# A change to a kernel

A Trainium2 kernel in raw Bass. Each change is traced through the code before it is run; then its result is given, and at the end why.

## The inputs

From the reference program:

~~~python
kernel_name = 'mk_recurrent_d1_jaxref_r4_da2846'
_drawn_inputs = setup_inputs
def setup_inputs(seed: int=0):
    np.random.seed(seed)
    _w = jnp.asarray
    def _L0_attn_setup():
        import jax, jax.numpy as jnp
        import numpy as np
        D_IN = 512
        D_OUT = 512
        NUM_HEADS = 16
        HEAD_DIM = D_OUT // NUM_HEADS
        BLOCK_SIZE = 512
        BATCH = 4
        key = jax.random.key(seed)
        k_x, k_q, k_k, k_v, k_o = jax.random.split(key, 5)
        scale = 1.0 / np.sqrt(D_IN)
        return {'x': jax.random.normal(k_x, (BATCH, BLOCK_SIZE, D_IN), dtype=jnp.float32), 'Wq': jax.random.normal(k_q, (D_OUT, D_IN), dtype=jnp.float32) * scale, 'Wk': jax.random.normal(k_k, (D_OUT, D_IN), dtype=jnp.float32) * scale, 'Wv': jax.random.normal(k_v, (D_OUT, D_IN), dtype=jnp.float32) * scale, 'Wo': jax.random.normal(k_o, (D_OUT, D_OUT), dtype=jnp.float32) * scale}
    _L0_attn_in = _L0_attn_setup()
    def _L0_ffn_setup():
        import jax, jax.numpy as jnp
        import numpy as np
        B, S, D, H = (4, 512, 512, 2048)
        def fwht(x):
            orig_shape = x.shape
            n = orig_shape[-1]
            x = x.reshape(-1, n)
            h = 1
            while h < n:
                xb = x.reshape(-1, n // (2 * h), 2, h)
                a = xb[:, :, 0, :]
                b = xb[:, :, 1, :]
                x = jnp.stack([a + b, a - b], axis=2).reshape(-1, n)
                h *= 2
            scale = jnp.asarray(1.0 / np.sqrt(n), dtype=x.dtype)
            return (x * scale).reshape(orig_shape)
        key = jax.random.key(seed)
        kx, k1, k2, k3 = jax.random.split(key, 4)
        x = jax.random.normal(kx, (B, S, D), dtype=jnp.float32)
        W1 = jax.random.normal(k1, (H, D), dtype=jnp.float32) * (1.0 / np.sqrt(D))
        W2 = jax.random.normal(k2, (D, H), dtype=jnp.float32) * (1.0 / np.sqrt(H))
        W3 = jax.random.normal(k3, (H, D), dtype=jnp.float32) * (1.0 / np.sqrt(D))
        return {'x': x, 'W1': W1, 'W2': W2, 'W3': W3}
    _L0_ffn_in = _L0_ffn_setup()
    _d = {'L0_attn_x': _L0_attn_in['x'], 'L0_attn_Wq': _L0_attn_in['Wq'], 'L0_attn_Wk': _L0_attn_in['Wk'], 'L0_attn_Wv': _L0_attn_in['Wv'], 'L0_attn_Wo': _L0_attn_in['Wo'], 'L0_ffn_W1': _L0_ffn_in['W1'], 'L0_ffn_W2': _L0_ffn_in['W2'], 'L0_ffn_W3': _L0_ffn_in['W3']}
    _x0 = _d['L0_attn_x']
    _d['L0_attn_x'] = jax.random.normal(jax.random.fold_in(jax.random.key(seed), 1), (2, 1024, 512), dtype=_x0.dtype)
    del _x0
    return _d
def setup_inputs(seed=0):
    import zlib
    import numpy as np
    out = dict(_drawn_inputs(seed))
    spreads = {}
    factors = {}
    for name, (base, spread) in spreads.items():
        noise = np.random.default_rng([zlib.crc32(name.encode()), seed]).standard_normal(out[name].shape)
        drawn = base * np.exp(spread * noise) if base else spread * noise
        out[name] = jnp.asarray(drawn.astype(out[name].dtype))
    for name, factor in factors.items():
        out[name] = (out[name] * factor).astype(out[name].dtype)
    return out
~~~

## The kernel

This version passes the check below. Parts that the changes do not touch are left out, as marked.

~~~python
import concourse.bass as bass
from concourse import mybir
from contextlib import ExitStack
import itertools
F32 = mybir.dt.float32
F32R = mybir.dt.float32r
F16 = mybir.dt.float16
BF16 = mybir.dt.bfloat16
ALU = mybir.AluOpType
ACT = mybir.ActivationFunctionType
AX = mybir.AxisListType
P = 128
B, S, D = 2, 1024, 512
HID = 2048
NH, DH = 16, 32
KT = D // P
# ... lines 17 to 59 left out
SCALE_AT, HIGH_AT = [1, 2], [2, 3]
# ... lines 61 to 67 left out
GROUPS = 4
# ... lines 69 to 74 left out
X16_ORDER = [t for g in sorted(X16_AFTER) for t in X16_AFTER[g]]
SCAN_AFTER = {10: (1,), 13: (2, 3)}
SQUARES_AFTER = {8: (0,), 13: (1,)}
SQUARES_OF_V = {4: (2,), 5: (3,)}
SCAN_FIRST, SCAN_GROUP = 4, 2
SPLIT_WK_AFTER, ROOT_AFTER = 1, 2
BUSY_FIRST, BUSY_LAST = 42, 6
STATS_AT = [(0, 1), (1, 1)]
NORM_AT = [(1, 0), (2, 0)]
FFN_ALL = NH * GROUPS * GMM
def ffn_upto(g):
    even, last = SLOTS - NS, SLOTS + 2
    if g < even:
        return FFN_PRE + (g + 1) // NS * GROUPS * GMM + sum(FFN_SHARE[:(g + 1) % NS])
    done = FFN_PRE + even * GROUPS * GMM // NS
    return min(FFN_ALL, done + (FFN_ALL - done) * (g + 1 - even) // (last + 1 - even))
def ffn_slot(i):
    return next(g for g in range(-1, SLOTS + DRAIN) if ffn_upto(g) > i)
# ... lines 93 to 98 stand in the diff
    with ctx:
        def sb(name, shape, dt, stack=ctx):
            return stack.enter_context(nc.sbuf_tensor(name, shape, dt))
        def bank(name, banks=1):
            return ctx.enter_context(nc.psum_tensor(name, [P, banks, W], F32))
        def sem(name):
            return ctx.enter_context(nc.semaphore(name))
        ident = sb("ident", [P, P], F32)
        had_r = sb("had_r", [P, P], F32R)
        v_scale = sb("v_scale", [P, D], F32)
        v_unscale = sb("v_unscale", [P, KT], F32)
        causal = sb("causal", [P, S], BF16)
        ident_b = sb("ident_b", [P, P], BF16)
        with ExitStack() as r:
            wv_raw = sb("wv_raw", [P, KT, D], F32, r)
            wht_mid = sb("wht_mid", [P, JT, P], F32, r)
        ctx_nat = sb("ctx_nat", [P, NT, D], F32)
        w13 = sb("w13", [P, 2, D], F32)
# ... lines 117 to 132 left out
        wv_hi = sb("wv_hi", [P, KT, D], F16)
        wv_lo = sb("wv_lo", [P, KT, D], F16)
# ... lines 135 to 139 left out
        with ExitStack() as r:
            qk_st16 = [sb(f"qk16_st{i}", [P, 2, 2 * S], F16, r) for i in (1, 2)]
        wo_hi = sb("wo_hi", [P, KT, D], F32R)
        wo_lo = sb("wo_lo", [P, KT, D], F32R)
        with ExitStack() as r:
# ... lines 145 to 148 left out
            p_hi = [sb(f"p_hi{s}", [P, widths[s]], F16, r) for s in range(NS)]
            p_lo = [sb(f"p_lo{s}", [P, widths[s]], F16, r) for s in range(NS)]
            squares = sb("squares", [P, 2 * D], F16, r)
            sb("room_after_p", [P, 4 * KT * S - 2 * sum(widths) - 2 * D], F16, r)
            w13_hi0 = sb("w13_hi0", [P, 2, D], F16, r)
            w13_lo0 = sb("w13_lo0", [P, 2, D], F16, r)
            mx = [sb(f"mx{i}", [P, NT], F32, r) for i in range(2)]
            with ExitStack() as q:
                m16_hi = sb("m16_hi", [NT, 2 * P], F16, q)[:, 0:P]
                m16_lo = sb("m16_lo", [NT, 2 * P], F16, q)[:, 0:P]
# ... lines 159 to 161 left out
            with ExitStack() as q:
                qk16_lo3 = sb("qk16_lo3", [P, 2 * W], F16, q)
# ... lines 164 to 167 left out
            x16_hi = sb("x16_hi", [P, KT, S], F16, r)
            x16_lo = sb("x16_lo", [P, KT, S], F16, r)
            vparts = sb("vparts", [P, NT, NH, VC], F16, r)
            with ExitStack() as q:
                qk16_hi = [sb(f"qk16_hi{i}", [P, 2 * W], F16, q)[:, 0:W] for i in range(NB)]
                qk16_lo = [t[:, 0:W] for t in (*(sb(f"qk16_lo{i}", [P, 2 * W], F16, q) for i in range(NB - 1)), qk16_lo3)]
# ... lines 174 to 177 left out
            w13_hi = [w13_hi0, sb("w13_hi1", [P, 2, D], F16, r)]
            w13_lo = [w13_lo0, sb("w13_lo1", [P, 2, D], F16, r)]
# ... lines 180 to 184 left out
            with ExitStack() as q:
                qk_st16.insert(0, sb("qk16_st0", [P, 2, 2 * S], F16, q))
# ... lines 187 to 189 left out
        g_hi = [sb("g_hi0", [P, JT // 2, D], F16)]
        sb("room_after_g_hi0", [P, JT // 2, D], F16)
        g_lo = [sb("g_lo0", [P, JT // 2, D], F16)]
        sb("room_after_g_lo0", [P, JT // 2, D], F16)
        ct_hi = [sb(f"ct_hi{i}", [P, KT, P], F32R) for i in range(2)]
        ct_lo = [sb(f"ct_lo{i}", [P, KT, P], F32R) for i in range(2)]
        g_hi.append(sb("g_hi1", [P, JT // 2, D], F16))
        sb("room_after_g_hi1", [P, JT // 2, D], F16)
        g_lo.append(sb("g_lo1", [P, JT // 2, D], F16))
        sb("room_after_g_lo1", [P, JT // 2 * D - 2 * P], F16)
        h_hi = [sb(f"h_hi{i}", [P, JT // 2, P], F16) for i in range(2)]
        w2_hi = [sb(f"w2_hi{i}", [P, D], F32R)[:] for i in range(2)]
        w2_lo = [sb(f"w2_lo{i}", [P, D], F32R)[:] for i in range(2)]
        h_lo = [sb(f"h_lo{i}", [P, JT // 2, P], F16) for i in range(2)]
# ... lines 204 to 216 left out
        split_hi, split_lo = sem("split_hi"), sem("split_lo")
# ... lines 218 to 220 left out
            sem(n) for n in ("xn_done", "xt_ps", "xt_hi_done", "xt_lo_done"))
        proj_ps, proj_hi_done, proj_lo_done = (sem(n) for n in ("proj_ps", "proj_hi_done", "proj_lo_done"))
        wv_in, wv_abs, bound_ps, v_scale_step, unscale_ps, unscale_done = (
            sem(n) for n in ("wv_in", "wv_abs", "bound_ps", "v_scale_step", "unscale_ps", "unscale_done"))
        wv_scaled, wv_hi_done, wv_lo_done = sem("wv_scaled"), sem("wv_hi_done"), sem("wv_lo_done")
        wo_in, wo_hi_done, wo_lo_done = sem("wo_in"), sem("wo_hi_done"), sem("wo_lo_done")
        qk_stored = [sem(f"qk_stored{i}") for i in range(NB)]
        wht_loaded = [sem(f"wht_loaded{i}") for i in range(2)]
        wht_step, wht_stored = sem("wht_step"), sem("wht_stored")
        ones_ready, ssq_ready = sem("ones_ready"), sem("ssq_ready")
        stack_in = [sem(f"stack_in{i}") for i in range(3)]
        max_ps, max_done, mt_ps, m_hi_done, m_lo_done, m_in = (
            sem(n) for n in ("max_ps", "max_done", "mt_ps", "m_hi_done", "m_lo_done", "m_in"))
        scores_ps, exp_done, mask_done, p_hi_done, p_lo_done, pv_done = (
            sem(n) for n in ("scores_ps", "exp_done", "mask_done", "p_hi_done", "p_lo_done", "pv_done"))
        max_begun, mask_begun = sem("max_begun"), sem("mask_begun")
        o_copied, rden_done, sum_done, ctx_done = (
            sem(n) for n in ("o_copied", "rden_done", "sum_done", "ctx_done"))
# ... lines 239 to 244 stand in the diff
            sem(n) for n in ("ct_ps", "ct_hi_done", "ct_lo_done", "attn_ps", "attn_done"))
        w2_sum, w2_sum_ps, g_scale_step = sem("w2_sum"), sem("w2_sum_ps"), sem("g_scale_step")
        wqk_sum, wqk_sum_ps, qk_scale_step = sem("wqk_sum"), sem("wqk_sum_ps"), sem("qk_scale_step")
        had_ready, w2_hi_done, w2_lo_done = sem("had_ready"), sem("w2_hi_done"), sem("w2_lo_done")
        had_ps, g_hi_done, g_lo_done, g_stored = (
            sem(n) for n in ("had_ps", "g_hi_done", "g_lo_done", "g_stored"))
        g_in = [sem(f"g_in{i}") for i in range(2)]
        h_hi_done = [sem(f"h_hi_done{i}") for i in range(2)]
        h_lo_done = [sem(f"h_lo_done{i}") for i in range(2)]
        h_used = [sem(f"h_used{i}") for i in range(2)]
        silu_t, silu_s = sem("silu_t"), sem("silu_s")
        silu_a = [sem(f"silu_a{i}") for i in range(2)]
        x_again = [sem(f"x_again{i}") for i in range(2)]
        y_done = [sem(f"y_done{i}") for i in range(2)]
        y_stored = [sem(f"y_stored{i}") for i in range(2)]
        block = ctx.enter_context(nc.Block())
        NQ = 2 * KT
        def split_no(b, i):
            return b * NQ + i
        raw = [*stage, w13[:, 0, :], w13[:, 1, :]]
        def weights_loaded(b, i):
            return (b * len(range(i % 5, NQ, 5)) + i // 5 + 1) * 16
# ... lines 267 to 269 left out
        def after(e, s, count):
            if count > 0:
                e.wait_ge(s, count)
# ... lines 273 to 296 left out
        def scan_tile(t):
            if t < SCAN_FIRST:
                return (w13[:], stages[:, 0:2, :], wv_raw[:, 0:2, :], wv_raw[:, 2:4, :])[t]
# ... lines 300 to 302 left out
        def scale_steps(t):
            return 5 * next(n + 1 for n, tiles in enumerate(scan_groups) if t in tiles)
# ... lines 305 to 327 left out
        def load_stack(sp, n):
            for part, of in enumerate((slice(0, 3, 2), slice(0, 4, 3), slice(1, 3))):
                rows, heads = slice(part * DH, (part + 1) * DH), slice(n % NH * DH, (n % NH + 1) * DH)
# ... lines 331 to 345 left out
        for j in range(1, NH):
            for r, at in enumerate(max_slots(j)):
# ... lines 348 to 354 left out
        WO_PLAN = {SLOTS - NS + at: kt for kt, at in enumerate(WO_AT)}
        GROUP_PLAN = {}
        for j in range(NH):
            for c in range(NC):
                for m in range(2):
                    GROUP_PLAN.setdefault(ffn_slot((j * GROUPS + 2 * c + m + 1) * GMM - 1), []).append((j, c, m))
        @block.sync
        def _(sp):
            begin_at_one(sp, *y_stored)
            def load_weight(b, i):
                if i >= 5:
                    sp.wait_ge(split_lo, split_no(b, i) - 4)
# ... lines 367 to 393 left out
            def project(b):
                for i in range(5 if b == 0 else NQ - 1, NQ):
                    load_weight(b, i)
                if b > 0:
                    sp.wait_ge(silu_s, b * NT)
                sp.dma_start(wv_raw[:], wv.rearrange("(k p) d -> p k d", p=P)).then_inc(wv_in, 16)
                if b == 0:
                    load_slab(1)
                for g, (c, m, o) in enumerate(QK_GROUPS):
                    sp.wait_ge(proj_lo_done, b * NG + g + 1)
                    for part in range(2):
                        if b == 0:
                            sp.dma_start(qk_parts[2 * m + part, o * P:(o + 1) * P, c * W:(c + 1) * W].bitcast(F32),
                                         (qk_hi, qk_lo)[part][g % NB][:].bitcast(F32)).then_inc(qk_stored[g % NB], 16)
                        else:
                            sp.dma_start(qk_parts16[2 * m + part, o * P:(o + 1) * P, c * W:(c + 1) * W],
                                         (qk16_hi, qk16_lo)[part][g % NB][:]).then_inc(qk_stored[g % NB], 16)
                    if b == 0 and g in SLABS:
                        step, slab = SLABS[g]
                        step(slab)
                    if b == 0:
# ... lines 415 to 421 stand in the diff
                        if b > 0:
                            for i in range(2):
                                sp.wait_ge(y_stored[i], 1 + b * (NT // 2) * 16)
                        load_stack(sp, b * NH)
# ... lines 426 to 432 stand in the diff
                    sp.wait_ge(w13_sum, t)
                elif t == 1:
                    sp.wait_ge(split_lo, NQ)
                elif t == 2:
                    sp.wait_ge(wv_lo_done, KT)
# ... lines 438 to 447 stand in the diff
                    for row, part in ((STACK, m_hi), (STACK + 1, m_lo)):
                        sp.dma_start(q_st[0][n % 3][row:row + 1, :].rearrange("o (t p) -> o t p", p=P).bitcast(F32),
                                     part[:].bitcast(F32)).then_inc(m_in, 16)
                else:
                    for row, part in ((STACK, m16_hi), (STACK + 1, m16_lo)):
                        sp.dma_start(q_st[1][n % NH % 3][row:row + 1, :].rearrange("o (t p) -> o t p", p=P), part[:]
                                     ).then_inc(m_in, 16)
            def heads(b):
                n0 = b * NH
                for j in range(NH):
                    n = n0 + j
                    if j + 2 < NH:
                        after(sp, scores_ps, n * NS)
# ... lines 461 to 467 stand in the diff
                        store_slab(2)
# ... lines 469 to 475 stand in the diff
                                 ).then_inc(wo_in, 16)
                sp.wait_ge(p_lo_done, (n0 + NH) * NS)
                if b == 0:
                    sp.wait_ge(wht_stored, D // P * 16)
                    for a in range(3):
                        load_w2b(a)
                    sp.wait_ge(wo_lo_done, (b + 1) * KT)
                    for a in range(3, 5):
                        load_w2b(a)
            def load_w2b(a):
                sp.dma_start(raw[a % 5], w2b_dram[a]).then_inc(w2_in[a % 5], 16)
            def tail(b):
                if b == 0:
                    for a in range(0, JT, 2):
                        for i in range(a + 5, min(a + 7, JT)):
                            sp.wait_ge(w2_lo_done, i - 4)
                            load_w2b(i)
                        sp.wait_ge(g_lo_done, a + 2)
                        half, at = divmod(a, JT // 2)
                        for part, src in ((0, g_hi), (1, g_lo)):
                            sp.dma_start(g_dram[part, :, a:a + 2, :], src[half][:, at:at + 2, :]
                                         ).then_inc(g_stored, 16)
                else:
                    sp.wait_ge(g_stored, JT * 16)
                    sp.wait_ge(pv_done, B * NH * NS)
                    for half in range(2):
                        for part, dst in ((0, g_hi), (1, g_lo)):
                            sp.dma_start(dst[half][:], g_dram[part, :, half * (JT // 2):(half + 1) * (JT // 2), :]
# ... lines 504 to 519 left out
                if b + 1 < B:
                    for i in range(5, NQ - 1):
# ... lines 522 to 536 left out
        def _(pool):
# ... lines 538 to 548 left out
            def slab_step(s, st, half, part):
                if s == D // P - 1:
                    src, dst = (wht_in[1], wht_in[0]) if st % 2 == 0 else (wht_in[0], wht_in[1])
                elif s == 2 and st >= 2:
                    src, dst = (wht_in[0], wht_in[1]) if st % 2 == 0 else (wht_in[1], wht_in[0])
                else:
                    src, dst = (wht_in[s % 2], wht_mid) if st % 2 == 0 else (wht_mid, wht_in[s % 2])
                h = 1 << st
                sv = src[:].rearrange("p (g two h) d -> p g two (h d)", two=2, h=h)
                dv = dst[:].rearrange("p (g two h) d -> p g two (h d)", two=2, h=h)
# ... lines 559 to 571 left out
                if n > 1:
                    at = (slice(None), slice(part * n // 2, (part + 1) * n // 2))
                    o, a, c = dv[at][:, :, half, :], sv[at][:, :, 0, :], sv[at][:, :, 1, :]
                else:
                    at = slice(part * h * P // 2, (part + 1) * h * P // 2)
                    o, a, c = dv[:, :, half, at], sv[:, :, 0, at], sv[:, :, 1, at]
                pool.tensor_tensor(o, a, c, ALU.subtract if half else ALU.add).then_inc(wht_step, 1)
            def transform_slab(s, stages=4):
                for st in range(stages):
                    for half in range(2):
                        for part in range(2):
                            slab_step(s, st, half, part)
# ... lines 584 to 589 left out
            def w13_low(n, piece):
                pool.wait_ge(w13_hi_done, 2 * n + piece // 2 + 1)
                at = (slice(None), piece // 2, slice(piece % 2 * (D // 2), (piece % 2 + 1) * (D // 2)))
                pool.wait_ge(w13_scaled, 2 * n + piece // 2 + 1)
                pool.tensor_tensor(w13_lo[n % 2][at], w13[at], w13_hi[n % 2][at], ALU.subtract
                                   ).then_inc(w13_lo_done, 1)
            def combine(n, c):
                pool.wait_ge(o_copied, n * NC + c + 1)
                pool.tensor_tensor(o_sb[c][:, :, 0:DH], o_sb[c][:, :, 0:DH], o_sb[c][:, :, DH:2 * DH], ALU.add
                                   ).then_inc(sum_done, 1)
                pool.wait_ge(rden_done, n * NC + c + 1)
                pool.wait_ge(sum_done, n * NC + c + 1)
                j = n % NH
                pool.tensor_tensor(ctx_nat[:, c * TPC:(c + 1) * TPC, j * DH:(j + 1) * DH], o_sb[c][:, :, 0:DH],
                                   rden[c][:].unsqueeze(2).broadcast_to([P, TPC, DH]), ALU.mult
                                   ).then_inc(ctx_done, 1)
            late = iter([(st, half, part) for st in range(2, 4) for half in range(2) for part in range(2)])
            def late_steps(count):
                for st, half, part in itertools.islice(late, count):
                    slab_step(2, st, half, part)
            def heads(b):
                for j in range(NH):
                    n = b * NH + j
                    for s in range(TPC):
# ... lines 614 to 620 stand in the diff
                    if n < 2:
                        late_steps(1)
                    mask(n * NS + 2 * TPC)
                    combine(n, 0)
                    for s in range(2 * TPC + 1, NS):
                        mask(n * NS + s)
                        if n < LAST_SLAB_AT - 1 and s >= NS - 2:
                            late_steps(1)
                        of = j - LAST_SLAB_AT
                        if b == 0 and 0 <= of < 8 and s >= NS - 2:
                            slab_step(D // P - 1, of // 2, of % 2, s - NS + 2)
                combine(b * NH + NH - 1, 1)
            for b in range(B):
                if b > 0:
                    pool.wait_ge(h_used[1], 1 + b * NT)
                pool.memset(vparts[:, :, :, 2 * DH:VN], 1.0).then_inc(ones_ready, 1)
                if b == 0:
                    pool.memset(ones_r[:].bitcast(F32), 1.0).then_inc(ones_ready, 1)
                    pool.memset(w13_ssq[:], 0.0).then_inc(ssq_ready, 1)
                    pool.memset(w2_ssq[:], 0.0).then_inc(ssq_ready, 1)
                    pool.memset(qk_ssq[:], 0.0).then_inc(ssq_ready, 1)
# ... lines 642 to 650 stand in the diff
        @block.scalar
        def _(act):
            def split_weight(b, i):
                act.wait_ge(weight_in[i % 5], weights_loaded(b, i))
                act.activation(w_hi[i // KT][:, i % KT, :], raw[i % 5], ACT.Copy).then_inc(split_hi, 1)
            def split_wv(b, kt):
                act.wait_ge(wv_scaled, b * KT + kt + 1)
                act.activation(wv_hi[:, kt, :], wv_raw[:, kt, :], ACT.Copy, scale=WV_TOP).then_inc(wv_hi_done, 1)
            def root(b, half):
                c = slice(half * TPC, (half + 1) * TPC)
                act.wait_ge(var_done, 2 * b + half + 1)
                act.activation(std[:, c], var[:, c], ACT.Sqrt).then_inc(sqrt_done, 1)
            def xt(b, t):
                act.wait_ge(xt_ps, b * NT + t + 1)
                if b > 0 and t == 0:
                    act.wait_ge(h_used[0], 1 + b * NT)
                act.activation(xt_hi[:, :, t * P:(t + 1) * P], xt_bank(t).rearrange("p (k c) -> p k c", k=KT),
                               ACT.Copy).then_inc(xt_hi_done, 1)
# ... lines 669 to 672 left out
            def project(b):
# ... lines 674 to 691 left out
                for g in range(NQK):
# ... lines 693 to 697 left out
                        root(b, 1)
                    for t in XT_AFTER.get(g, ()):
                        xt(b, t)
                    if g - 1 in WV_AT:
                        for kt in WV_AT[g - 1]:
                            split_wv(b, kt)
                    for t in X16_AFTER.get(g, ()):
                        x16(b, t)
                    if b == 0:
                        for t in SQUARES_AFTER.get(g, ()):
                            w13_squares(t)
                        for slab, piece in W2_SQUARES.get(g, ()):
                            w2_squares(slab, piece)
                if b == 0:
                    act.wait_ge(had_in, 16)
                    act.activation(had_r[:], had[:], ACT.Copy).then_inc(had_ready, 1)
                for t in range(NT):
                    g = NQK + t
# ... lines 716 to 726 stand in the diff
                        for slab, piece in W2_SQUARES_OF_V.get(t, ()):
                            w2_squares(slab, piece)
                        if t in QK_SQUARES_OF_V:
                            for piece in range(2):
                                wqk_squares(QK_SQUARES_OF_V[t], piece)
                    if t == MT_BEFORE - 1:
                        maxima_hi(b * NH)
            def wqk_squares(m, piece):
                act.wait_ge(ssq_ready, 3)
                after(act, wqk_sum, 2 * m + piece)
                act.activation(squares[:], w_hi[m][:, 2 * piece:2 * piece + 2, :].rearrange("p k d -> p (k d)").bitcast(F32),
# ... lines 738 to 745 stand in the diff
                c, k = STEPS[q % NS]
                need, end = score_cols(c, k)
                start = score_start(q // NS, need, end)
                act.wait_ge(scores_ps, q + 1)
                after(act, p_lo_done, q - NE + 1)
                act.activation(expd[q % NE][:, 0:end - need], SB[q % 2][:, 0, need - start:end - start],
                               ACT.Exp, scale=1.0 if q < NH * NS else qk_back[:, 0:1]).then_inc(exp_done, 1)
            def probs_hi(q):
                n, s = divmod(q, NS)
                need, end = score_cols(*STEPS[s])
                act.wait_ge(exp_done, q + 1)
                if diagonal(s) is not None:
                    act.wait_ge(mask_done, masks_before(n, s) + 1)
                after(act, pv_done, q - NS + 1)
                act.activation(p_hi[s][:], expd[q % NE][:, 0:end - need], ACT.Copy
                               ).then_inc(p_hi_done, 1)
            def copy_o(n, c):
                act.wait_ge(pv_done, n * NS + (NS if c else TPC))
                after(act, ctx_done, (n - 1) * NC + c + 1)
                act.activation(o_sb[c][:], O[:, 0, 0:TPC * VN].rearrange("p (t v) -> p t v", v=VN), ACT.Copy
                               ).then_inc(o_copied, 1)
            def tanh(n, c):
                act.wait_ge(ffn_ps, n * GROUPS + 2 * c + 1)
# ... lines 769 to 772 left out
                after(act, w13_scale_step, scale_steps(n) if n < NH else 0)
                act.activation(hidden_part(n, c), F[0][:], ACT.Tanh, scale=w13_half[:, n % NH:n % NH + 1]).then_inc(tanh_done, 1)
            def w13_squares(n):
                if n == 0:
                    act.wait_ge(w13_in, 16)
# ... lines 778 to 780 left out
                act.activation(scan_tile(n) if n else w13_hi[0][:], scan_tile(n), ACT.Square,
                               accum_out=w13_ssq[:, n:n + 1]).then_inc(w13_sum, 1)
            def w2_squares(slab, piece):
                column = w2_squares_done(slab - 1) + piece
                act.wait_ge(ssq_ready, 2)
                if slab == 0 and piece == 0:
                    act.wait_ge(x16_lo_done, x16_no(0, 5))
                if column:
                    act.wait_ge(w2_sum, column)
                if slab < 3:
                    act.wait_ge(wht_step, (slab + 1) * 16)
                else:
                    act.wait_ge(wht_loaded[1], 32)
                v = wht_in[slab % 2][:].rearrange("p a d -> p (a d)")
                if slab < 2:
                    act.activation(SB[1][:, 0, :], v[:, piece * W:(piece + 1) * W], ACT.Square,
                                   accum_out=w2_ssq[:, column:column + 1]).then_inc(w2_sum, 1)
                else:
                    act.activation(squares[:], v[:, piece * 2 * D:(piece + 1) * 2 * D], ACT.Square,
                                   scale=1.0 if slab == 2 else 4.0,
# ... lines 801 to 806 stand in the diff
                act.wait_ge(mt_ps, n + 1)
                if n - 1 in SUM_PLAN:
                    act.wait_ge(w13_sum_ps, SUM_PLAN[n - 1] + 1)
                if n - 1 == W2_SUM_AT:
                    act.wait_ge(w2_sum_ps, 1)
                if n - 1 == W2_SUM_AT:
                    act.wait_ge(wqk_sum_ps, 1)
                after(act, m_in, n * 32)
                if n < NH:
                    act.activation(m_hi[:], X[0:NT, 0, 0:P], ACT.Copy, scale=-1.0).then_inc(m_hi_done, 1)
                else:
                    act.activation(m16_hi[:], X[0:NT, 0, 0:P], ACT.Copy, scale=-1.0 / M_TOP).then_inc(m_hi_done, 1)
            def heads(b):
                n0 = b * NH
                act.preload_act_table(ACT.Exp)
                act.wait_ge(split_lo, split_no(b, NQ))
                for i in range(NB):
                    act.wait_ge(qk_stored[i], (b + 1) * (NQK // NB) * QK_STORES)
                for g in range(SLOTS + DRAIN):
                    j, s = divmod(g, NS)
                    if s == COPY_AT[0] and j < NH:
                        copy_o(n0 + j, 0)
                    if s == COPY_AT[1] and j > 0:
                        copy_o(n0 + j - 1, 1)
                    if g < SLOTS:
                        exp(n0 * NS + g)
                    if 1 <= g <= SLOTS:
                        probs_hi(n0 * NS + g - 1)
                    for jf, c, m in GROUP_PLAN.get(g - 1, []):
                        if m == 0:
                            tanh(n0 + jf, c)
                    if b == 0 and s == SQUARES_AT and j + SCAN_FIRST < NH:
                        w13_squares(j + SCAN_FIRST)
# ... lines 840 to 848 stand in the diff
                    if 0 <= g - SLOTS - CT_AT - 1 < 2:
                        ct_high(b, g - SLOTS - CT_AT - 1)
            def ct_high(b, t):
                act.wait_ge(ct_ps, b * NT + t + 1)
                if t >= 2:
                    act.wait_ge(attn_ps, b * NT + t - 1)
                act.activation(ct_hi[t % 2][:], ct_bank(t).rearrange("p (k c) -> p k c", k=KT),
                               ACT.Copy).then_inc(ct_hi_done, 1)
            def tail(b):
                def hidden_hi(t, halves=(0, 1)):
                    for i in halves:
                        act.wait_ge(h_used[i], 1 + t + b * NT)
                        act.activation(h_hi[i][:], hidden[:, i * (JT // 2):(i + 1) * (JT // 2), bass.ds(t * P, P)],
                                       ACT.Copy).then_inc(h_hi_done[i], 1)
                def w2_high(a):
                    act.wait_ge(w2_in[a % 5], (a // 5 + 1) * 16)
                    if a >= 2:
                        act.wait_ge(had_ps, a - 1)
# ... lines 867 to 918 left out
        def _(dve):
            begin_at_one(dve, *silu_a)
            def split_weight(b, i):
                dve.wait_ge(split_hi, split_no(b, i) + 1)
                hi, lo = w_hi[i // KT], w_lo[i // KT]
                dve.tensor_tensor(lo[:, i % KT, :], raw[i % 5], hi[:, i % KT, :].bitcast(F32),
                                  ALU.subtract).then_inc(split_lo, 1)
# ... lines 926 to 952 left out
            def statistics(b, half):
                for t in range(half * TPC, (half + 1) * TPC):
                    for i, (first, _) in enumerate(X_PARTS):
# ... lines 956 to 988 left out
            def scale_of_w13(n):
# ... lines 990 to 992 left out
                dve.tensor_scalar(power, w13_sum_bank(n).bitcast(mybir.dt.int32), 1, 0x7F800000,
                                  ALU.logical_shift_right, ALU.bitwise_and).then_inc(w13_scale_step, 1)
                dve.wait_ge(w13_scale_step, 5 * n + 1)
                dve.tensor_scalar(scale, power, 0x7F800000, 0, ALU.bitwise_xor, ALU.bitwise_or
                                  ).then_inc(w13_scale_step, 1)
                dve.tensor_scalar(w13_half[at], w13_pow[at], 2.0 ** 49 / X_TOP, None, ALU.mult
                                  ).then_inc(w13_scale_step, 1)
                dve.scalar_tensor_tensor(w13_unscale[at], w13_pow[at], 2.0 ** 100 / X_TOP ** 2, w13_pow[at], ALU.mult,
                                         ALU.mult).then_inc(w13_scale_step, 1)
                dve.wait_ge(w13_scale_step, 5 * n + 2)
                dve.tensor_scalar(w13_scale[at], w13_scale[at], 2.0 ** -51, 2.0 ** 76, ALU.mult, ALU.min
                                  ).then_inc(w13_scale_step, 1)
            def scale_of_g():
# ... lines 1006 to 1008 left out
                dve.wait_ge(w13_scale_step, scale_steps(JT - 1))
# ... lines 1010 to 1139 left out
            def split_wo(b, kt):
# ... lines 1141 to 1143 left out
                dve.tensor_scalar(wo_hi[:, kt, :], w13[:, kt % 2, :], v_unscale[:, kt:kt + 1], None, ALU.mult
                                  ).then_inc(wo_hi_done, 1)
                dve.wait_ge(wo_hi_done, b * KT + kt + 1)
                dve.scalar_tensor_tensor(wo_lo[:, kt, :], w13[:, kt % 2, :], v_unscale[:, kt:kt + 1],
                                         wo_hi[:, kt, :].bitcast(F32), ALU.mult, ALU.subtract
                                         ).then_inc(wo_lo_done, 1)
# ... lines 1150 to 1156 left out
            def hide(n, c):
                dve.wait_ge(gate_done, n * NC + c + 1)
                dve.wait_ge(ffn_ps, n * GROUPS + 2 * c + 2)
                dve.scalar_tensor_tensor(hidden_part(n, c), hidden_part(n, c), H_BACK, F[1][:], ALU.mult, ALU.mult
                                         ).then_inc(hidden_done, 1)
            def heads(b):
                n0 = b * NH
                for g in range(SLOTS + DRAIN):
                    j, s = divmod(g, NS)
                    for jm, r in MAX_PLAN.get(g - 1, []):
                        maxima(n0 + jm, r)
                    if 1 <= g <= SLOTS:
                        probs_lo(n0 * NS + g - 1)
                    if s == COPY_AT[0] and j < NH:
                        denominators(n0 + j, 0)
                    if s == COPY_AT[1] and j > 0:
                        denominators(n0 + j - 1, 1)
                    for jf, c, m in GROUP_PLAN.get(g - 1, []):
                        if m == 0:
                            gate(n0 + jf, c)
                        else:
                            hide(n0 + jf, c)
                    if g - 1 in WO_PLAN:
                        split_wo(b, WO_PLAN[g - 1])
                    if g - 1 in MT_PLAN:
                        maxima_lo(n0 + MT_PLAN[g - 1])
# ... lines 1183 to 1262 left out
        def _(pe):
# ... lines 1264 to 1279 left out
            def project(b):
                def first_groups():
                    def products(g, p):
                        r = QK_GROUPS[g][2]
                        w, v = (w_hi, w_hi, w_lo)[p][0], (xt_hi, xt_lo, xt_hi)[p]
                        for kt in range(KT):
                            if g == 0 and p == 0:
                                pe.wait_ge(split_hi, split_no(b, kt) + 1)
                            if g == 0 and p == 2:
                                pe.wait_ge(split_lo, split_no(b, kt) + 1)
# ... lines 1290 to 1302 left out
                def group(g):
# ... lines 1304 to 1308 left out
                    if g < NQK:
                        c, m, r = QK_GROUPS[g]
                        pe.wait_ge(xt_lo_done, b * NT + (c + 1) * TPC)
                        pe.wait_ge(split_lo, split_no(b, (m + 1) * KT))
# ... lines 1313 to 1380 left out
            def maxima(n, r):
# ... lines 1382 to 1384 left out
                if r == 1:
                    after(pe, m_lo_done, n)
                else:
                    after(pe, max_done, n * NT + r - 1)
                if r == 1 and n == 0:
                    pe.wait_ge(w13_scale_step, 1)
                if r == 1 and n - 2 in SUM_PLAN:
                    pe.wait_ge(w13_scale_step, 5 * SUM_PLAN[n - 2] + 1)
# ... lines 1393 to 1406 left out
            def scores(q):
# ... lines 1408 to 1413 left out
                after(pe, exp_done, q - 1)
                pe.matmul(SB[q % 2][:, 0, 0:end - start], k_st[n // NH][n % NH % 3][0:STACK + 2, k * P:(k + 1) * P],
                          q_st[n // NH][n % NH % 3][0:STACK + 2, start:end], start=True, stop=True).then_inc(scores_ps, 1)
            def context(q):
# ... lines 1418 to 1420 left out
                if s == 0 and n % NH == 0:
                    pe.wait_ge(proj_lo_done, (n // NH + 1) * NG)
                if k == 0:
                    after(pe, o_copied, n * NC + c)
                pe.wait_ge(p_lo_done, q + 1)
                v = vparts[:, k, n % NH, 0:VN]
                for t in range(need // P, end // P):
                    at = t * P - need
                    first = (t - c * TPC) * VN
                    pe.matmul(O[:, 0, first:first + VN], p_hi[s][:, at:at + P], v, start=k == 0 and t == c * TPC, stop=False,
                              skip_group_check=True)
                    mm = pe.matmul(O[:, 0, first + DH:first + VN], p_lo[s][:, at:at + P], v[:, DH:VN], start=False,
                                   stop=t == k,
                                   skip_group_check=True)
                mm.then_inc(pv_done, 1)
            def ffn(n, first, end):
                for i in range(first, end):
                    g, k = divmod(i, GMM)
# ... lines 1439 to 1445 stand in the diff
                        after(pe, hidden_done if m else gate_done, n * NC + c)
                    w = (w13_hi, w13_hi, w13_lo)[p][n % 2][:, m, kt * P:(kt + 1) * P]
                    v = (x16_hi, x16_lo, x16_hi)[p][:, kt, c * W:(c + 1) * W]
                    mm = pe.matmul(F[m][:, 0, :], w, v, start=k == 0, stop=k == GMM - 1)
                    if k == GMM - 1:
                        mm.then_inc(ffn_ps, 1)
            def heads(b):
                n0 = b * NH
                pe.wait_ge(ones_ready, 4 * (b + 1) + 1)
                pe.wait_ge(proj_lo_done, (b + 1) * NG - 2)
                def some_ffn(at, upto):
                    while at < upto:
                        j, i = divmod(at, GROUPS * GMM)
                        end = min(GROUPS * GMM, i + upto - at)
                        ffn(n0 + j, i, end)
                        at += end - i
                for g in range(SLOTS + DRAIN):
                    if g < SLOTS - 2 and g % 2 == 0:
                        scores(n0 * NS + g)
                        scores(n0 * NS + g + 1)
                    elif SLOTS - 2 <= g < SLOTS:
                        scores(n0 * NS + g)
# ... lines 1468 to 1470 left out
                    for jm, r in MAX_PLAN.get(g, []):
                        maxima(n0 + jm, r)
                    for first, end in CTX_PLAN.get(g, []):
                        for q in range(first, end):
                            context(n0 * NS + q)
                    if g in MT_PLAN:
                        transpose_maxima(n0 + MT_PLAN[g])
# ... lines 1478 to 1482 left out
                    if g == SLOTS + CT_AT:
                        pe.wait_ge(ctx_done, (n0 + NH - 1) * NC + 1)
                        pe.wait_ge(max_done, (n0 + NH) * NT)
                        pe.wait_ge(m_lo_done, n0 + NH)
# ... lines 1487 to 1499 left out
            def tail(b):
# ... lines 1501 to 1511 left out
                def attention_out(t):
                    if t == 0:
                        pe.wait_ge(wo_lo_done, (b + 1) * KT)
# ... lines 1515 to 1565 left out
def kernel(L0_attn_x, L0_attn_Wq, L0_attn_Wk, L0_attn_Wv, L0_attn_Wo, L0_ffn_W1, L0_ffn_W2, L0_ffn_W3):
# ... lines 1567 to 1575 left out
    arrays = {
# ... lines 1577 to 1581 left out
        "w1w3": np.ascontiguousarray(np.stack([tiles(L0_ffn_W1), tiles(L0_ffn_W3)], axis=2)),
# ... lines 1583 to 1586 left out
    args = [nc.dram_tensor(n, a.shape, mybir.dt.from_np(a.dtype), kind="ExternalInput").ap()
            for n, a in arrays.items()]
    out = nc.dram_tensor("out", (B, S, D), F32, kind="ExternalOutput").ap()
# ... lines 1590 to 1592 left out
~~~

## The check

Each version is built for the chip and then run in the instruction-level simulator with its race detector on. The run must end, and the outputs must be finite and agree with the reference within bounds. A version can fail by a data race, a semaphore race, a deadlock, NaN or inf, wrong values, a read of memory that it has not written, or a refusal by the build. The simulator fills memory that was never written with NaN and refuses most reads of bytes that still belong to an earlier tile.

## Change 1, to the kernel above

~~~diff
--- before.py
+++ after.py
@@ -93,6 +93,7 @@
 def build(nc, x, wq, wk, wv, wo, w1w3, w2, hadamard, out):
     qk_parts = nc.dram_tensor("qk_parts", [4, D, S], F32R, kind="Internal").ap()
     qk_parts16 = nc.dram_tensor("qk_parts16", [4, D, S], F16, kind="Internal").ap()
+    w13_parts = nc.dram_tensor("w13_parts", [NH, 2, P, 2, D], F16, kind="Internal").ap()
     w2b_dram = nc.dram_tensor("w2_butterflied", [JT, P, D], F32, kind="Internal").ap()
     g_dram = nc.dram_tensor("w2_transformed", [2, P, JT, D], F16, kind="Internal").ap()
     ctx = ExitStack()
@@ -239,6 +240,7 @@
         x16_hi_done, x16_lo_done = sem("x16_hi_done"), sem("x16_lo_done")
         w13_scaled, w13_sum, w13_sum_ps, w13_scale_step, scan_in = sem("w13_scaled"), sem("w13_sum"), sem("w13_sum_ps"), sem("w13_scale_step"), [sem(f"scan_in{i}") for i in range(3)]
         w13_in, w13_hi_done, w13_lo_done = sem("w13_in"), sem("w13_hi_done"), sem("w13_lo_done")
+        w13_stored, w13_back = sem("w13_stored"), [sem(f"w13_back{i}") for i in range(2)]
         ffn_ps, tanh_done, gate_done, hidden_done = (
             sem(n) for n in ("ffn_ps", "tanh_done", "gate_done", "hidden_done"))
         ct_ps, ct_hi_done, ct_lo_done, attn_ps, attn_done = (
@@ -415,7 +417,7 @@
                         for t in SCAN_AFTER.get(g, ()):
                             scan_w13(t)
                     if g == KT:
-                        load_w13(b * NH)
+                        (load_w13, reload_w13)[b](b * NH)
                     if g == FIRST_STACK:
                         for i in range(NB):
                             sp.wait_ge(qk_stored[i], (b * (NQK // NB) + (FIRST_HEAD_GROUP - i) // NB + 1) * QK_STORES)
@@ -426,7 +428,9 @@
                         load_stack(sp, b * NH + 1)
                 for i in range(NB):
                     sp.wait_ge(qk_stored[i], (b + 1) * (NQK // NB) * QK_STORES)
-                load_w13(b * NH + 1)
+                (load_w13, reload_w13)[b](b * NH + 1)
+                if b == 0:
+                    store_w13(0)
                 store_maxima(b * NH)
             def scan_w13(t):
                 if t > SCAN_FIRST:
@@ -438,10 +442,18 @@
                 sp.dma_start(scan_tile(t), w1w3[t]).then_inc(scan_in[t % 3], 16)
             def load_w13(n):
                 after(sp, w13_lo_done, 4 * n)
-                after(sp, wo_lo_done, n // NH * KT)
-                if n % NH == 0:
-                    sp.wait_ge(split_lo, split_no(n // NH, 5))
-                sp.dma_start(w13[:], w1w3[n % NH]).then_inc(w13_in, 16)
+                if n == 0:
+                    sp.wait_ge(split_lo, split_no(0, 5))
+                sp.dma_start(w13[:], w1w3[n]).then_inc(w13_in, 16)
+            def store_w13(n):
+                for part, src in enumerate((w13_hi, w13_lo)):
+                    sp.dma_start(w13_parts[n, part], src[n % 2][:]).then_inc(w13_stored, 16)
+            def reload_w13(n):
+                if n == NH:
+                    sp.wait_ge(w13_stored, NH * 32)
+                after(sp, ffn_ps, (n - 1) * GROUPS)
+                for part, dst in enumerate((w13_hi, w13_lo)):
+                    sp.dma_start(dst[n % 2][:], w13_parts[n % NH, part]).then_inc(w13_back[n % 2], 16)
             def store_maxima(n):
                 sp.wait_ge(m_lo_done, n + 1)
                 if n < NH:
@@ -461,7 +473,11 @@
                         load_stack(sp, n + 2)
                         if b == 0 and j + SCAN_FIRST < NH:
                             scan_w13(j + SCAN_FIRST)
-                        load_w13(n + 2)
+                        if b == 0:
+                            load_w13(n + 2)
+                            store_w13(n + 1)
+                    if b > 0 and 1 <= j < NH - 1:
+                        reload_w13(n + 1)
                     if j + 1 < NH:
                         store_maxima(n + 1)
                     if b == 0 and j == LAST_SLAB_AT - 1:
@@ -469,7 +485,11 @@
                         load_slab(3)
                     if b == 0 and j == LAST_SLAB_AT + 8:
                         store_slab(D // P - 1)
-                sp.wait_ge(w13_lo_done, 4 * (n0 + NH))
+                if b == 0:
+                    sp.wait_ge(w13_lo_done, 4 * NH)
+                    store_w13(NH - 1)
+                else:
+                    sp.wait_ge(split_lo, split_no(b, NQ))
                 for half in range(2):
                     after(sp, wo_lo_done, b * KT + 2 * half if half else 0)
                     sp.dma_start(w13[:], wo[half * 2 * P:(half + 1) * 2 * P, :].rearrange("(k p) d -> p k d", p=P)
@@ -614,7 +634,7 @@
                         mask(n * NS + s)
                     if j > 0:
                         combine(n - 1, 1)
-                    if j + 1 < NH:
+                    if b == 0 and j + 1 < NH:
                         for piece in range(4):
                             pool.wait_ge(exp_done, n * NS + 4 + piece)
                             w13_low(n + 1, piece)
@@ -642,9 +662,9 @@
                     pool.wait_ge(xn_done, NT)
                     transform_slab(0)
                     transform_slab(1)
-                for piece in range(4):
-                    w13_low(b * NH, piece)
                 if b == 0:
+                    for piece in range(4):
+                        w13_low(0, piece)
                     transform_slab(2, 2)
                 heads(b)
             end_phase(pool, 1)
@@ -716,11 +736,11 @@
                     act.wait_ge(proj_ps, b * NG + g + 1)
                     act.activation(vparts[:, t, :, DH:2 * DH], group_bank(g).rearrange("p (h d) -> p h d", h=NH),
                                    ACT.Copy, scale=V_BACK).then_inc(proj_hi_done, 1)
-                    if t == 1:
+                    if b == 0 and t == 1:
                         for m in range(2):
-                            scale_w13(b * NH, m)
+                            scale_w13(0, m)
                         for m in range(2):
-                            w13_high(b * NH, m)
+                            w13_high(0, m)
                     if b == 0:
                         for tile in SQUARES_OF_V.get(t, ()):
                             w13_squares(tile)
@@ -738,8 +758,7 @@
                                ACT.Square, accum_out=qk_ssq[:, 2 * m + piece:2 * m + piece + 1]).then_inc(wqk_sum, 1)
             def scale_w13(n, m):
                 act.wait_ge(w13_in, (n + 1) * 16)
-                if n < NH:
-                    act.wait_ge(w13_scale_step, scale_steps(n))
+                act.wait_ge(w13_scale_step, scale_steps(n))
                 act.activation(w13[:, m, :], w13[:, m, :], ACT.Copy, scale=w13_scale[:, n % NH:n % NH + 1]
                                ).then_inc(w13_scaled, 1)
             def exp(q):
@@ -801,6 +820,7 @@
                                    accum_out=w2_ssq[:, column:column + 1]).then_inc(w2_sum, 1)
             def w13_high(n, m):
                 after(act, ffn_ps, (n - 1) * GROUPS)
+                after(act, w13_stored, (n - 1) * 32)
                 act.wait_ge(w13_scaled, 2 * n + m + 1)
                 act.activation(w13_hi[n % 2][:, m, :], w13[:, m, :], ACT.Copy).then_inc(w13_hi_done, 1)
             def maxima_hi(n):
@@ -840,9 +860,9 @@
                     if b == 0 and (j, s) in W2_SQUARES_OF_HEAD:
                         w2_squares(*W2_SQUARES_OF_HEAD[j, s])
                     for m in range(2):
-                        if s == SCALE_AT[m] and j + 1 < NH:
+                        if b == 0 and s == SCALE_AT[m] and j + 1 < NH:
                             scale_w13(n0 + j + 1, m)
-                        if s == HIGH_AT[m] and j + 1 < NH:
+                        if b == 0 and s == HIGH_AT[m] and j + 1 < NH:
                             w13_high(n0 + j + 1, m)
                     if g - 1 in MT_PLAN:
                         maxima_hi(n0 + MT_PLAN[g - 1])
@@ -1439,7 +1459,10 @@
                     c, m = divmod(g, 2)
                     kt, p = divmod(k, 3)
                     if i == 0:
-                        pe.wait_ge(w13_lo_done, 4 * (n + 1))
+                        if n < NH:
+                            pe.wait_ge(w13_lo_done, 4 * (n + 1))
+                        else:
+                            pe.wait_ge(w13_back[n % 2], (n - NH) // 2 * 32 + 32)
                     if g == 1 and k == 0 and n % NH == 0:
                         pe.wait_ge(proj_lo_done, (n // NH + 1) * NG)
                     if k == 0:
~~~

### Trace

1. Hunks in order.
- DRAM tensor `w13_parts` [16, 2, 128, 2, 512] F16.
- New semaphores `w13_stored` (one) and `w13_back` (two).
- SP at `g == KT`: `load_w13` for b=0, `reload_w13` for b=1.
- SP at the end of `project`: the same choice for head 1, plus `store_w13(0)` in b=0.
- `load_w13` loses its second-batch waits; `store_w13` and `reload_w13` are new.
- SP `heads`: `load_w13(n + 2)` then `store_w13(n + 1)` in b=0, `reload_w13(n + 1)` in b=1.
- SP before the load of `wo`: `w13_lo_done` and the last store in b=0, a `split_lo` wait in b=1.
- Pool: `w13_low` only for b=0, in two places.
- Act: `scale_w13` and `w13_high` only for b=0, in two places; the `n < NH` guard goes.
- Act `w13_high` gains `after(act, w13_stored, (n - 1) * 32)`.
- PE `ffn`: in the second batch the wait is on `w13_back[n % 2]`.

2. Shapes and legality. `store_w13` copies `w13_hi[n % 2][:]`, [128, 2, 512] F16, into `w13_parts[n, part]`, [128, 2, 512] F16. The reload has equal shapes the other way. There is no cast, so issue from SP is legal; the source and destination are SBUF and DRAM, and the last dimension is contiguous with 512 elements. The DRAM tensor holds 16·2·128·1024 F16 values and takes no SBUF. This closes.

3. Coverage of `w13_parts`. `store_w13(0)` runs at the end of `project(0)`. In `heads(0)`, j=0 stores 1, j=7 stores 8, and j=13 (the last with `j + 2 < NH`) stores 14. After the loop `store_w13(NH - 1)` stores 15. That is 16 heads, 32 DMAs, 512 increments. `reload_w13(16)` waits `NH * 32` = 512, the total of all stores, so every byte read back was written. The total can only be met by all of them, and SP issues the later reloads after that wait. This closes.

4. Does a store read finished parts? `store_w13(0)` follows `load_w13(1)`, whose `after(sp, w13_lo_done, 4)` means all four pieces of head 0. For j=0, `load_w13(2)` waits 8, which covers head 1, and `store_w13(1)` follows. For j=13, `load_w13(15)` waits 60, which covers head 14. `w13_low` itself waits `w13_hi_done`, so the high parts are also done. The last store waits 64. The source is complete in each case.

5. Does the reload keep its slots ordered? `reload_w13(16)` waits `ffn_ps` 60, heads 0 to 14, so slot 0 has no reader left. `reload_w13(17)` waits 64, head 15, slot 1. In `heads(1)`, j=1 gives n=17 and `reload_w13(18)` waits 68, head 16; j=14 gives n=30 and `reload_w13(31)` waits 120, heads to 29. Heads 18 to 31 are all reloaded.
PE waits for head 16 `w13_back[0]` ≥ 32, head 17 `w13_back[1]` ≥ 32, head 18 `w13_back[0]` ≥ 64, head 31 `w13_back[1]` ≥ 7·32+32 = 256. The reload of head 18 is issued only after head 16's products, which began after `w13_back[0]` reached 32. Each of these two semaphores therefore has only one reload's pair in flight. This is clean.

6. Is the slot memory free in the second batch at `g == KT`? `w13_hi0` follows `room_after_p` in a stack some of whose overlay peers are in the omitted lines. In b=0 Act writes `w13_hi[0][:]` in `w13_squares(0)` at group 8, within the QK groups. The reload in b=1 is at group 4, and whether a peer is still read there cannot be settled from the printed lines. `w13_hi1` comes after a nested stack that holds `qk16_hi`; the reload of head 17 follows the full `qk_stored` waits. Nothing here is held against the change.

7. Removed waits for `w13` in batch two. The load of `wo` now waits `split_lo` `split_no(1, NQ)`, since `raw` includes two halves of `w13` as weight staging. In b=1 no `load_w13` writes it, so `w13_lo_done` has nothing to protect. In b=0 the wait 4·16 is kept. This closes.

8. `w13_stored` in the first batch. The waits are in `w13_high(n, m)`: `after(act, w13_stored, (n - 1) * 32)`. For n=2 the value is 32 and should mean that `store_w13(0)` has read slot 0. Which increments can be pending at that moment?
- SP at the end of `project(0)`: `load_w13(1)`, then `store_w13(0)`, +16 and +16.
- SP in `heads(0)`, j=0: `load_w13(2)` waits `w13_lo_done` ≥ 8, then immediately `store_w13(1)`, +16 and +16 on the same semaphore.
- Act: `w13_high(2, m)` at j=1, after `scale_w13(2, m)`, which waits `w13_in` ≥ 48, the landing of `load_w13(2)`.

9. Does anything make `store_w13(1)` wait for `store_w13(0)` to complete? `w13_lo_done` ≥ 8 comes from Pool's `w13_low(1)`, which needs `w13_hi_done` for head 1. Act's `w13_high(1, m)` has count (1-1)·32 = 0, and `after` emits nothing for 0. The printed SP waits between are `w13_lo_done` and the `m_lo_done` in `store_maxima(0)`; none names `w13_stored`. So both stores can be in flight together, four DMAs on one semaphore.

10. Could a wait of another engine close it? The first possible wait for `w13_stored` is this same `w13_high(2, 0)`. The data it waits for was loaded by `load_w13(2)`, issued just ahead of `store_w13(1)`. So SP normally has `store_w13(1)` issued before or while Act waits, and no wait makes SP hold it until Act has passed. Since nothing else printed waits on store 0, the order is open both ways.

11. Does one SP queue give an order? The Trainium skill's DMA page says completion is not FIFO per issuing engine, and that two DMAs in flight on one semaphore can fill each other's counts; it asks for one semaphore per in-flight slot. Hence 32 can be reached with the high part of store 0 and the high part of store 1, while the low part of store 0 is still reading. Pool's `w13_low(2)` would then overwrite `w13_lo[0]` during that read.

12. Middle and last trips. n=8: the wait is 224 = stores 0 to 6, while `store_w13(7)` was issued at j=6 after only `w13_lo_done` ≥ 32. The chain to `w13_high(7)` proves 192, stores 0 to 5, so stores 6 and 7 can overlap. n=15: the wait is 448, stores 0 to 13, with store 14 issued at j=13 behind `w13_lo_done` ≥ 60; stores 13 and 14 overlap. The fault repeats in every trip from n=2.

13. Comparison with `w13_in`, also single: `load_w13(n)` waits `w13_lo_done` 4n, which already implies that load n-1 arrived, so one load is in flight. `m_in` likewise: the next pair follows `m_lo_done`, behind Act's wait on the earlier pair. `w13_stored` has no such link.

14. Deadlock: `w13_high(2)` needs store 0, which needs `w13_lo_done` 4, which is produced ahead of `heads(0)`. `reload_w13(17)` needs the FFN of head 15, done in `heads(0)` or its drain. No cycle shows.

15. Weighing. The ambiguous wait at `w13_stored` ≥ 32 is met first and depends on the program's ordering, not on a rare value. The possible overwrite of a slot still being stored is its consequence and would be the second reading. The overlay question of step 6 stays open and weaker. The forecast is a semaphore race: increments of `store_w13(1)` can meet the wait meant for `store_w13(0)`.

Verdict before the run: it fails with a semaphore race (chance of passing: 10 in 100).

### Result

The version passed the check. It also gave the right result on a Trainium2 chip.

## Why change 1 passed

A near version deadlocked:

~~~text
DeadlockException: Deadlock detected!
simulate(): machine quiescent with 10 timeline(s) still parked — deadlock:
  Core 0: SP is stuck at I-464 (EventSemaphore, just before kernel.py:456): w13_stored (Sem188) is 480 and must be >= 512. Everything found on this core that adds to it has run; SP I-338 (DMACopy, kernel.py:450) is the last in program order.
  Core 0: ACT is stuck at I-4451 (Activation, kernel.py:702): qk_stored1 (Sem146) is 160 and must be >= 192. SP I-468 (DMACopy, kernel.py:411) would add 16, but comes 3 instructions after I-464, where SP is stuck; 5 more instructions would add to it.
[cut]
~~~

From that version to this one:

~~~diff
--- before.py
+++ after.py
@@ -477,6 +477,6 @@
                             load_w13(n + 2)
                             store_w13(n + 1)
-                        else:
-                            reload_w13(n + 2)
+                    if b > 0 and 1 <= j < NH - 1:
+                        reload_w13(n + 1)
                     if j + 1 < NH:
                         store_maxima(n + 1)
@@ -488,4 +488,5 @@
                 if b == 0:
                     sp.wait_ge(w13_lo_done, 4 * NH)
+                    store_w13(NH - 1)
                 else:
                     sp.wait_ge(split_lo, split_no(b, NQ))
~~~

The whole scheme hangs on `sp.wait_ge(w13_stored, NH * 32)`, with NH = 16 and so 512. `store_w13(0)` runs at the end of `project(0)`, the loop stores heads 1 to 14, and `store_w13(NH - 1)` stores head 15. Sixteen stores of two DMAs, 16 each, make exactly 512.

The near version lacks that last store. Its message says `w13_stored (Sem188) is 480 and must be >= 512`, and that everything found that adds to it has run: 15 · 32 = 480. ACT, parked on `qk_stored1`, waits for a DMA that comes after SP's stuck wait.

Slot reuse holds too. `load_w13(n)` is issued on SP after `store_w13(n - 2)` and before `store_w13(n - 1)`. `scale_w13` waits `w13_in` ≥ (n + 1) · 16 before `w13_high(n)` can run. By the Trainium skill's DMA page, a 128-partition transfer uses all 16 engines. Within each engine's ring a later packet's write comes after an earlier packet's read. So the full count for `load_w13(n)` means that the older store has read its slot. Whether the race detector reasons this way is not shown.

The trace in hindsight. Steps 10 and 11 went wrong. Step 9 said no wait makes store 1 follow the completion of store 0. That is true, but it is not the question; what matters for the slot is whether store 0 has read it when Act passes. Step 10 called the order of store 1 and Act's wait open both ways; that alone is no race, since store 1's increments are also safe when they are ordered after store 0's. Step 8 had quoted `w13_in` ≥ 48 and drew nothing from it. `load_w13(2)` sits behind `store_w13(0)` on the SP queue, and both span 128 partitions. In each ring the load's writes come after store 0's reads, so its full count implies that store 0 has read its slot.

Step 11's case, with the low part of store 0 still being read when 32 passes, therefore cannot occur under that rule. It used the warning about shared semaphores without this intervening load. Step 12's overlaps may exist, but are harmless: for n=15, `load_w13(15)` follows `store_w13(13)`. Its last sentence, that the fault repeats in every trip from n=2, is therefore false, and the pass refutes the semaphore race forecast in step 15. The second fault named, an overwrite of a slot being stored, is absent from the passing version.

Step 3's count was right and is what the near version's message confirms.

To carry over. When stores through DRAM share one counting semaphore, count every issue against the total waited for. Before calling a slot behind an intermediate wait unsafe, check whether the consumer also waits for a later DMA on the same queue and all 16 engines, whose full count proves that the older store's reads are done.
